# Whole adaLN block (tanh-resonance attention plus 8-expert top-2 MoE) in raw Bass with hand-placed semaphores

A Trainium2 kernel in raw Bass, reviewed for correctness before it was run.

## The reference

~~~python
import numpy as np
import jax
import jax.numpy as jnp
def _softmax(x, axis=-1):
    return jax.nn.softmax(x, axis=axis)
def _gelu(x):
    return jax.nn.gelu(x, approximate=True)
def _silu(x):
    return jax.nn.silu(x)
def _sigmoid(x):
    return jax.nn.sigmoid(x)
def _layernorm(x, axis=-1, eps=1e-05):
    m = jnp.mean(x, axis=axis, keepdims=True)
    v = jnp.var(x, axis=axis, keepdims=True)
    return (x - m) / jnp.sqrt(v + eps)
def _scatter_add(tgt, idx, src, axis=0):
    return tgt.at[idx].add(src)
def _segment_sum(src, seg, n):
    return jax.ops.segment_sum(src, seg, n)
kernel_name = 'mk_adaln_d1_jaxref_r8_98c7db'
def setup_inputs(seed: int=0):
    np.random.seed(seed)
    _w = jnp.asarray
    def _L0_attn_setup():
        import jax, jax.numpy as jnp
        import numpy as np
        DIM = 128
        HEADS = 16
        HEAD_DIM = DIM // HEADS
        COLLAPSE_THRESHOLD = 0.27
        SHARPNESS = 15.0
        LN_EPS = 1e-05
        NORM_EPS = 1e-12
        def _layernorm(x, gamma, beta):
            mu = jnp.mean(x, axis=-1, keepdims=True)
            var = jnp.mean(jnp.square(x - mu), axis=-1, keepdims=True)
            return (x - mu) * jax.lax.rsqrt(var + LN_EPS) * gamma + beta
        def _l2_normalize(x):
            n = jnp.sqrt(jnp.sum(jnp.square(x), axis=-1, keepdims=True))
            return x / jnp.maximum(n, NORM_EPS)
        key = jax.random.key(seed)
        ks = jax.random.split(key, 9)
        B, T = (2, 256)
        s = 1.0 / np.sqrt(DIM)
        sh = 1.0 / np.sqrt(HEAD_DIM)
        return {'x': jax.random.normal(ks[0], (B, T, DIM), dtype=jnp.float32), 'w_q': jax.random.normal(ks[1], (DIM, DIM), dtype=jnp.float32) * s, 'w_k': jax.random.normal(ks[2], (DIM, DIM), dtype=jnp.float32) * s, 'w_v': jax.random.normal(ks[3], (DIM, DIM), dtype=jnp.float32) * s, 'g_q': jax.random.normal(ks[4], (HEAD_DIM,), dtype=jnp.float32) * sh, 'g_k': jax.random.normal(ks[5], (HEAD_DIM,), dtype=jnp.float32) * sh, 'w_o': jax.random.normal(ks[6], (DIM, DIM), dtype=jnp.float32) * s, 'b_o': jnp.zeros((DIM,), dtype=jnp.float32), 'gamma': jnp.ones((DIM,), dtype=jnp.float32), 'beta': jnp.zeros((DIM,), dtype=jnp.float32)}
    _L0_attn_in = _L0_attn_setup()
    def _L0_ffn_setup():
        import jax, jax.numpy as jnp
        import numpy as np
        D, F, E, K = (128, 344, 8, 2)
        key = jax.random.key(seed)
        k0, k1, k2, k3, k4 = jax.random.split(key, 5)
        s = 0.02
        x = jax.random.normal(k0, (2, 64, D), jnp.float32)
        Ws = jax.random.normal(k1, (D, E), jnp.float32) * s
        bs = jnp.zeros((E,), jnp.float32)
        Wg = jax.random.normal(k2, (E, D, F), jnp.float32) * s
        Wu = jax.random.normal(k3, (E, D, F), jnp.float32) * s
        Wd = jax.random.normal(k4, (E, F, D), jnp.float32) * s
        return {'x': x, 'Ws': Ws, 'bs': bs, 'Wg': Wg, 'Wu': Wu, 'Wd': Wd}
    _L0_ffn_in = _L0_ffn_setup()
    _L0_c = _w((lambda *s: np.random.randn(*s).astype(np.float32) * 0.05)(4, 128))
    _L0_wmod = _w((lambda *s: np.random.randn(*s).astype(np.float32) * 0.05)(128, 6 * 128) * 128 ** (-0.5))
    _d = {'L0_attn_x': _L0_attn_in['x'], 'L0_attn_w_q': _L0_attn_in['w_q'], 'L0_attn_w_k': _L0_attn_in['w_k'], 'L0_attn_w_v': _L0_attn_in['w_v'], 'L0_attn_g_q': _L0_attn_in['g_q'], 'L0_attn_g_k': _L0_attn_in['g_k'], 'L0_attn_w_o': _L0_attn_in['w_o'], 'L0_attn_b_o': _L0_attn_in['b_o'], 'L0_attn_gamma': _L0_attn_in['gamma'], 'L0_attn_beta': _L0_attn_in['beta'], 'L0_ffn_Ws': _L0_ffn_in['Ws'], 'L0_ffn_bs': _L0_ffn_in['bs'], 'L0_ffn_Wg': _L0_ffn_in['Wg'], 'L0_ffn_Wu': _L0_ffn_in['Wu'], 'L0_ffn_Wd': _L0_ffn_in['Wd'], 'L0_c': _L0_c, 'L0_wmod': _L0_wmod}
    _x0 = _d['L0_attn_x']
    _d['L0_attn_x'] = jax.random.normal(jax.random.fold_in(jax.random.key(seed), 1), (4, 512, 128), dtype=_x0.dtype)
    del _x0
    return _d
def reference(L0_attn_x, L0_attn_w_q, L0_attn_w_k, L0_attn_w_v, L0_attn_g_q, L0_attn_g_k, L0_attn_w_o, L0_attn_b_o, L0_attn_gamma, L0_attn_beta, L0_ffn_Ws, L0_ffn_bs, L0_ffn_Wg, L0_ffn_Wu, L0_ffn_Wd, L0_c, L0_wmod):
    def _L0_attn_ref(x, w_q, w_k, w_v, g_q, g_k, w_o, b_o, gamma, beta):
        import jax, jax.numpy as jnp
        import numpy as np
        DIM = 128
        HEADS = 16
        HEAD_DIM = DIM // HEADS
        COLLAPSE_THRESHOLD = 0.27
        SHARPNESS = 15.0
        LN_EPS = 1e-05
        NORM_EPS = 1e-12
        def _layernorm(x, gamma, beta):
            mu = jnp.mean(x, axis=-1, keepdims=True)
            var = jnp.mean(jnp.square(x - mu), axis=-1, keepdims=True)
            return (x - mu) * jax.lax.rsqrt(var + LN_EPS) * gamma + beta
        def _l2_normalize(x):
            n = jnp.sqrt(jnp.sum(jnp.square(x), axis=-1, keepdims=True))
            return x / jnp.maximum(n, NORM_EPS)
        B, T, D = x.shape
        x_norm = _layernorm(x, gamma, beta)
        q = (x_norm @ w_q).reshape(B, T, HEADS, HEAD_DIM).transpose(0, 2, 1, 3)
        k = (x_norm @ w_k).reshape(B, T, HEADS, HEAD_DIM).transpose(0, 2, 1, 3)
        v = (x @ w_v).reshape(B, T, HEADS, HEAD_DIM).transpose(0, 2, 1, 3)
        q = _l2_normalize(q)
        k = _l2_normalize(k)
        align = jnp.einsum('bhqd,bhkd->bhqk', q, k)
        resonance = 0.5 + 0.5 * jnp.tanh((align - COLLAPSE_THRESHOLD) * SHARPNESS)
        gate_q = 0.25 + 0.75 * jax.nn.sigmoid(jnp.einsum('bhtd,d->bht', q, g_q))
        gate_k = 0.25 + 0.75 * jax.nn.sigmoid(jnp.einsum('bhtd,d->bht', k, g_k))
        modulation = resonance * gate_q[..., :, None] * gate_k[..., None, :]
        fused = jnp.einsum('bhqk,bhkd->bhqd', modulation, v)
        fused = fused.transpose(0, 2, 1, 3).reshape(B, T, HEADS * HEAD_DIM)
        return fused @ w_o + b_o
    def _L0_ffn_ref(x, Ws, bs, Wg, Wu, Wd):
        import jax, jax.numpy as jnp
        import numpy as np
        D, F, E, K = (128, 344, 8, 2)
        b, n, d = x.shape
        xt = x.reshape(-1, d)
        logits = xt @ Ws + bs
        topk_w, topk_idx = jax.lax.top_k(logits, K)
        topk_w = jax.nn.softmax(topk_w, axis=-1)
        combine = jnp.sum(jax.nn.one_hot(topk_idx, E, dtype=xt.dtype) * topk_w[..., None], axis=1)
        g = jnp.einsum('td,edf->tef', xt, Wg)
        u = jnp.einsum('td,edf->tef', xt, Wu)
        h = jax.nn.silu(g) * u
        y = jnp.einsum('tef,efd->ted', h, Wd)
        out = jnp.einsum('ted,te->td', y, combine)
        return out.reshape(b, n, d)
    x = L0_attn_x
    mod = (_silu(L0_c) @ L0_wmod).reshape(L0_c.shape[0], 6, 1, -1)
    sa, ca, ga, sb, cb, gb = (mod[:, 0], mod[:, 1], mod[:, 2], mod[:, 3], mod[:, 4], mod[:, 5])
    ga = (2 * (ga >= 0) - 1) * jnp.maximum(jnp.abs(ga), 0.25)
    gb = (2 * (gb >= 0) - 1) * jnp.maximum(jnp.abs(gb), 0.25)
    h = _layernorm(x, axis=-1) * (1 + ca) + sa
    x = x + ga * _L0_attn_ref(h, L0_attn_w_q, L0_attn_w_k, L0_attn_w_v, L0_attn_g_q, L0_attn_g_k, L0_attn_w_o, L0_attn_b_o, L0_attn_gamma, L0_attn_beta)
    h = _layernorm(x, axis=-1) * (1 + cb) + sb
    x = x + gb * _L0_ffn_ref(h, L0_ffn_Ws, L0_ffn_bs, L0_ffn_Wg, L0_ffn_Wu, L0_ffn_Wd)
    return x
_drawn_inputs = setup_inputs
def setup_inputs(seed=0):
    import zlib
    import numpy as np
    out = dict(_drawn_inputs(seed))
    spreads = {'L0_attn_b_o': (0.0, 0.587),
     'L0_attn_gamma': (1.0, 0.2),
     'L0_attn_beta': (0.0, 0.1),
     'L0_ffn_bs': (0.0, 0.8)}
    factors = {'L0_ffn_Ws': 8.0, 'L0_ffn_Wg': 8.0, 'L0_ffn_Wu': 8.0, 'L0_ffn_Wd': 8.0}
    for name, (base, spread) in spreads.items():
        noise = np.random.default_rng([zlib.crc32(name.encode()), seed]).standard_normal(out[name].shape)
        drawn = base * np.exp(spread * noise) if base else spread * noise
        out[name] = jnp.asarray(drawn.astype(out[name].dtype))
    for name, factor in factors.items():
        out[name] = (out[name] * factor).astype(out[name].dtype)
    return out
~~~

## The kernel

A first version; none has passed the check yet.

The kernel runs the whole block on one core, with five engine programs joined by explicit semaphores. All small PSUM results before the expert FFN pass through a three-bank ring `R` whose order is fixed in advance by `USE`. Attention runs four heads at a time on 32-row and 32-column tiles of TensorE, with q, k and the FFN operands split into float32r high and low parts. The preparation of batch b+1, the tail of batch b-1 and the expert weight splitting are interleaved with the attention of batch b.

~~~python
from contextlib import ExitStack
import concourse.bass as bass
from concourse import mybir
ALU = mybir.AluOpType
ACT = mybir.ActivationFunctionType
AX_X = mybir.AxisListType.X
F32 = mybir.dt.float32
F32R = mybir.dt.float32r
I32 = mybir.dt.int32
U32 = mybir.dt.uint32
P = 128
HEADS = 16
QUADS = 4
LANES = 4
THRESHOLD = 0.27
SHARPNESS = 15.0
LN_EPS = 1e-5
NORM_EPS = 1e-12
RSQRT_MAGIC = 0x5F3759DF
def adaln_block(nc, x, w_q, w_k, w_v, g_q, g_k, w_o, b_o, gamma, beta, Ws, bs, Wg, Wu, Wd, c, wmod, out):
    B, T, D = x.shape
    HD = D // HEADS
    TT = T // P
    E, _, F = Wg.shape
    FC = -(-F // P)
    FLAST = F - (FC - 1) * P
    NT = B * TT
    STEPS = QUADS * TT
    assert D == P and HD == 8 and T == TT * P and LANES * QUADS == HEADS and TT == 4
    ctx = ExitStack()
    with ctx:
        def sb(name, shape, dt=F32):
            return ctx.enter_context(nc.sbuf_tensor(name, shape, dt))
        def sem(name):
            return ctx.enter_context(nc.semaphore(name))
        tanh = sb("tanh", [P, 4, 2, T])
        wm = tanh[:, 0].rearrange("p a t -> p (a t)")[:, 0:6 * D]
        silub = tanh[:, 1].rearrange("p a t -> p (a t)")[:, 0:B * P].rearrange("p (b q) -> p b q", b=B)
        sg = tanh[:, 2, :, 0:F]
        hid = tanh[:, 3, :, 0:FC * P]
        ident = sb("ident", [P, P])
        ones = sb("ones", [P, 1])
        mhalf = sb("mhalf", [P, TT])
        tanh_bias = sb("tanh_bias", [P, 1])
        wqk = sb("wqk", [P, 2, D])
        wv = sb("wv", [P, D])
        wvp = sb("wvp", [P, D])
        wo = sb("wo", [P, D])
        ws = sb("ws", [P, E])
        bsb = sb("bsb", [P, E])
        gqk = sb("gqk", [P, 2, HD])
        gam = sb("gam", [P, 1])
        bet = sb("bet", [P, 1])
        bo = sb("bo", [P, D])
        cT = sb("cT", [P, B])
        siluc = sb("siluc", [P, B])
        mod = sb("mod", [P, B, 6, D])
        mtmp = sb("mtmp", [P, 2, D])
        gab = sb("gab", [P, B, D])
        wgh = sb("wgh", [P, E, F], F32R)
        wgl = sb("wgl", [P, E, F], F32R)
        wuh = sb("wuh", [P, E, F], F32R)
        wul = sb("wul", [P, E, F], F32R)
        wdh = sb("wdh", [P, E, FC, D], F32R)
        wdl = sb("wdl", [P, E, FC, D], F32R)
        wraw = sb("wraw", [P, 2, FC * D])
        iota8 = sb("iota8", [P, E])
        xin = sb("xin", [P, B, TT, D])
        x1 = xin
        h2T = sb("h2T", [P, TT, D])
        h2h = sb("h2h", [P, NT, P], F32R)
        h2l = sb("h2l", [P, NT, P], F32R)
        lg = sb("lg", [P, NT, E])
        st = sb("st", [P, TT, 6])
        mv = sb("mv", [P, TT, 2])
        ve = sb("ve", [P, TT])
        rstd = sb("rstd", [P, TT])
        hh = sb("hh", [P, TT, D])
        hn = sb("hn", [P, TT, D])
        hT = sb("hT", [P, TT, P])
        xnT = sb("xnT", [P, TT, P])
        qkv = sb("qkv", [P, 3, TT, D])
        sq = sb("sq", [P, 2, TT, D])
        ss = sb("ss", [P, 2 * TT * HEADS])
        yr = sb("yr", [P, 2 * TT * HEADS])
        yt = sb("yt", [P, 2 * TT * HEADS])
        qn = qkv[:, 0:2]
        ex = sb("ex", [P, 2, TT, HEADS, 2, 2, HD])
        dots = sb("dots", [P, 2, TT, HEADS])
        gt = sb("gt", [P, 2, TT, HEADS])
        gate = sb("gate", [P, 2, TT, HEADS])
        gqe = sb("gqe", [P, TT, D])
        gv = sb("gv", [P, TT, D])
        gvz = sb("gvz", [P, TT, QUADS, LANES, 32])
        QA = sb("QA", [P, QUADS, TT * P], F32R)
        KA = sb("KA", [P, QUADS, TT * P], F32R)
        GQT = sb("GQT", [P, TT * P])
        Cs = sb("Cs", [P, 1])
        fT = sb("fT", [P, TT * P])
        xb = sb("xb", [P, TT, D])
        st2 = sb("st2", [P, TT, 6])
        mv2 = sb("mv2", [P, TT, 2])
        ve2 = sb("ve2", [P, TT])
        rstd2 = sb("rstd2", [P, TT])
        h2 = sb("h2", [P, TT, D])
        topi = sb("topi", [P, NT, 8], U32)
        free = sq[:].rearrange("p a t d -> p (a t d)")
        top = free[:, 0:NT * 8].rearrange("p (t k) -> p t k", k=8)
        topf = free[:, NT * 8:NT * 16].rearrange("p (t k) -> p t k", k=8)
        wts = free[:, NT * 16:NT * 24].rearrange("p (t k) -> p t k", k=8)
        oh = free[:, NT * 24:NT * 40].rearrange("p (a t k) -> p a t k", a=2, k=8)
        w12 = free[:, NT * 40:NT * 42].rearrange("p (a t) -> p a t", a=2)
        dl = free[:, NT * 42:NT * 43]
        th = free[:, NT * 43:NT * 44]
        ytmp = sb("ytmp", [P, D])
        hTh = QA[:, 0:2, 0:FC * P].rearrange("p a (k q) -> p a k q", k=FC)
        hTl = KA[:, 0:2, 0:FC * P].rearrange("p a (k q) -> p a k q", k=FC)
        S = ctx.enter_context(nc.psum_tensor("S", [P, 2, 2, 512], F32))
        AV = ctx.enter_context(nc.psum_tensor("AV", [P, 512], F32))
        R = ctx.enter_context(nc.psum_tensor("R", [P, 3, 512], F32))
        s_c, s_wm, s_wqkv, s_small, s_bo = sem("s_c"), sem("s_wm"), sem("s_wqkv"), sem("s_small"), sem("s_bo")
        s_x = [sem(f"s_x{b}") for b in range(B)]
        s_wo = sem("s_wo")
        s_raw = [sem("s_raw0"), sem("s_raw1")]
        out_stored = sem("out_stored")
        ident_ready = sem("ident_ready")
        consts_ready = sem("consts_ready")
        silu_c_ready = sem("silu_c_ready")
        silu_b_ready = sem("silu_b_ready")
        mod_ps = sem("mod_ps")
        mod_ready = sem("mod_ready")
        wvp_ready = sem("wvp_ready")
        gab_ready = sem("gab_ready")
        dve_chain = sem("dve_chain")
        pool_chain = sem("pool_chain")
        var_ready = sem("var_ready")
        rstd_ready = sem("rstd_ready")
        hn_ready = sem("hn_ready")
        xT_ready = sem("xT_ready")
        qkv_ready = sem("qkv_ready")
        sq_ready = sem("sq_ready")
        rn_ready = sem("rn_ready")
        qn_ready = sem("qn_ready")
        prod_ready = sem("prod_ready")
        hi_ready = sem("hi_ready")
        lo_ready = sem("lo_ready")
        dots_ready = sem("dots_ready")
        gt_ready = sem("gt_ready")
        gate_ready = sem("gate_ready")
        gv_ready = sem("gv_ready")
        gqe_ready = sem("gqe_ready")
        gvz_ready = sem("gvz_ready")
        ring_full = sem("ring_full")
        ring_free = sem("ring_free")
        operand_ready = sem("operand_ready")
        scores_ready = sem("scores_ready")
        tanh_ready = sem("tanh_ready")
        av_done = sem("av_done")
        fused_ready = sem("fused_ready")
        xb_ready = sem("xb_ready")
        var2_ready = sem("var2_ready")
        rstd2_ready = sem("rstd2_ready")
        xh2_ready = sem("xh2_ready")
        h2_ready = sem("h2_ready")
        h2l_ready = sem("h2l_ready")
        split_ready = sem("split_ready")
        wsplit = sem("wsplit")
        wlo = sem("wlo")
        dl_ready = sem("dl_ready")
        th_ready = sem("th_ready")
        gu_ready = sem("gu_ready")
        silu_ready = sem("silu_ready")
        hid_ready = sem("hid_ready")
        hidT_ps = sem("hidT_ps")
        hTh_ready = sem("hTh_ready")
        hTl_ready = sem("hTl_ready")
        down_done = sem("down_done")
        y_ready = sem("y_ready")
        yo_ready = sem("yo_ready")
        xs = x.rearrange("b (p t) d -> p b t d", t=TT)
        outs = out.rearrange("b (p t) d -> p b t d", t=TT)
        NW = 2 * E
        def copies(a, u):
            e4 = ex[:, a].rearrange("p t h u v d -> p (t h) u v d")
            return (e4[:, :, 0, u], e4[:, :, 1, u]) if a == 0 else (e4[:, :, u, 0], e4[:, :, u, 1])
        block = ctx.enter_context(nc.Block())
        USE = {}
        order = []
        def use(*key):
            USE[key] = len(order)
            order.append(key)
        def start_uses(b):
            use("h", b)
            use("hn", b)
        def qkv_uses(b):
            for tt in range(TT):
                use("qkv", b, tt)
        def gate_uses(b):
            use("gate", b)
            use("csum", b)
        def operand_uses(b):
            for i in range(QUADS):
                use("q", b, i)
                use("k", b, i)
        def post_uses(b):
            use("wo", b)
            use("h2T", b)
            use("logit", b)
        for b in range(B):
            use("mod", b, 0)
            use("mod", b, 1)
        start_uses(0)
        qkv_uses(0)
        operand_uses(0)
        for b in range(B):
            if b + 1 < B:
                start_uses(b + 1)
            gate_uses(b)
            if b + 1 < B:
                qkv_uses(b + 1)
            if b >= 1:
                post_uses(b - 1)
            if b + 1 < B:
                operand_uses(b + 1)
        post_uses(B - 1)
        @block.sync
        def _(sp):
            sp.dma_start(wm[:], wmod).then_inc(s_wm, 16)
            sp.dma_start(xin[:, 0], xs[:, 0]).then_inc(s_x[0], 16)
            sp.dma_start(wqk[:, 0], w_q).then_inc(s_wqkv, 16)
            sp.dma_start(wqk[:, 1], w_k).then_inc(s_wqkv, 16)
            sp.dma_start(wv[:], w_v).then_inc(s_wqkv, 16)
            for lane in range(LANES):
                src = w_o.rearrange("(i j d) n -> j i d n", i=QUADS, j=LANES)[lane]
                for i in range(QUADS):
                    r0 = 32 * lane + HD * i
                    sp.dma_start(wo[r0:r0 + HD, :], src[i]).then_inc(s_wo, 16)
            for b in range(1, B):
                sp.dma_start(xin[:, b], xs[:, b]).then_inc(s_x[b], 16)
            sp.dma_start(bo[:], b_o.partition_broadcast(P)).then_inc(s_bo, 16)
            sp.wait_ge(consts_ready, 1)
            for n in range(3 * E):
                if n >= 2:
                    sp.wait_ge(wlo, n - 1)
                if n < NW:
                    W = Wg if n < E else Wu
                    sp.dma_start(wraw[:, n % 2, 0:F], W[n % E]).then_inc(s_raw[n % 2], 16)
                else:
                    e = n - NW
                    sp.dma_start(wraw[:, n % 2, 0:(FC - 1) * D],
                                 Wd[e, 0:(FC - 1) * P].rearrange("(k p) d -> p k d", p=P)).then_inc(s_raw[n % 2], 16)
                    sp.dma_start(wraw[0:FLAST, n % 2, (FC - 1) * D:FC * D],
                                 Wd[e, (FC - 1) * P:F]).then_inc(s_raw[n % 2], 16)
            for t in range(NT):
                sp.wait_ge(yo_ready, t + 1)
                sp.dma_start(outs[:, t // TT, t % TT], x1[:, t // TT, t % TT]).then_inc(out_stored, 16)
            sp.wait_ge(out_stored, 16 * NT)
        @block.gpsimd
        def _(pool):
            g = nc.gpsimd
            chain = [0]
            def link(ins):
                chain[0] += 1
                ins.then_inc(pool_chain, 1)
                pool.wait_ge(pool_chain, chain[0])
            link(g.memset(ident[:], 0.0))
            g.affine_select(out=ident[:], in_=ident[:], compare_op=ALU.not_equal, fill=1.0, base=0,
                            pattern=[[-1, P]], channel_multiplier=1).then_inc(ident_ready, 1)
            g.memset(mhalf[:], -0.5)
            g.memset(gvz[:], 0.0)
            g.memset(wraw[:], 0.0)
            g.memset(tanh_bias[:], -THRESHOLD * SHARPNESS)
            g.memset(ones[:], 1.0)
            g.iota(iota8[:], [[1, E]], base=0, channel_multiplier=0,
                   allow_small_or_imprecise_dtypes=True).then_inc(consts_ready, 1)
            pool.wait_ge(s_wqkv, 48)
            g.tensor_copy(wvp[:].rearrange("p (j i d) -> p i j d", j=LANES, i=QUADS),
                          wv[:].rearrange("p (i j d) -> p i j d", i=QUADS, j=LANES)).then_inc(wvp_ready, 1)
            def power(dst, src, ready, n):
                pool.wait_ge(ready, n)
                return g.tensor_tensor(dst, src, mhalf[:], ALU.pow)
            def weights(n):
                pool.wait_ge(wsplit, n + 1)
                if n < NW:
                    hi, lo = ((wgh, wgl), (wuh, wul))[n // E]
                    e = n % E
                    g.tensor_tensor(lo[:, e], wraw[:, n % 2, 0:F], hi[:, e].bitcast(F32),
                                    ALU.subtract).then_inc(wlo, 1)
                else:
                    e = n - NW
                    g.tensor_tensor(wdl[:, e].rearrange("p k d -> p (k d)"), wraw[:, n % 2],
                                    wdh[:, e].rearrange("p k d -> p (k d)").bitcast(F32),
                                    ALU.subtract).then_inc(wlo, 1)
            def norms(b):
                power(rstd[:], ve[:], var_ready, 2 * b + 1).then_inc(rstd_ready, 1)
                power(rstd[:], ve[:], var_ready, 2 * b + 2).then_inc(rstd_ready, 1)
            def squares(b):
                pool.wait_ge(ring_free, USE[("qkv", b, TT - 1)] + 1)
                if b >= 1:
                    pool.wait_ge(dots_ready, b)
                g.tensor_tensor(sq[:], qkv[:, 0:2], qkv[:, 0:2], ALU.mult).then_inc(sq_ready, 1)
            def unit_qk(b):
                pool.wait_ge(rn_ready, b + 1)
                g.tensor_tensor(qn[:].rearrange("p a t (h d) -> p (a t h) d", d=HD),
                                qkv[:, 0:2].rearrange("p a t (h d) -> p (a t h) d", d=HD),
                                yr[:].unsqueeze(2).to_broadcast([P, 2 * TT * HEADS, HD]),
                                ALU.mult).then_inc(qn_ready, 1)
                pool.wait_ge(qn_ready, b + 1)
                for a in range(2):
                    last = g.tensor_tensor(sq[:, a].rearrange("p t (h d) -> p (t h) d", d=HD),
                                           qn[:, a].rearrange("p t (h d) -> p (t h) d", d=HD),
                                           gqk[:, a].unsqueeze(1).to_broadcast([P, TT * HEADS, HD]), ALU.mult)
                last.then_inc(prod_ready, 1)
            def lo_parts(b):
                pool.wait_ge(hi_ready, b + 1)
                for a in range(2):
                    src = qn[:, a].rearrange("p t (h d) -> p (t h) d", d=HD)
                    for u in range(2):
                        hi, dst = copies(a, u)
                        last = g.tensor_tensor(dst, src, hi, ALU.subtract)
                last.then_inc(lo_ready, 1)
            def gated(b):
                pool.wait_ge(gate_ready, b + 1)
                if b >= 1:
                    pool.wait_ge(ring_full, USE[("csum", b - 1)] + 1)
                for tt in range(TT):
                    gk = gate[:, 1, tt].rearrange("p (i j) -> p j i", j=LANES)
                    last = g.tensor_tensor(gv[:, tt].rearrange("p (j i d) -> p j i d", j=LANES, d=HD),
                                           qkv[:, 2, tt].rearrange("p (j i d) -> p j i d", j=LANES, d=HD),
                                           gk.unsqueeze(3).to_broadcast([P, LANES, QUADS, HD]), ALU.mult)
                last.then_inc(gv_ready, 1)
                for tt in range(TT):
                    gq = gate[:, 0, tt].rearrange("p (i j) -> p j i", j=LANES)
                    last = g.tensor_copy(gqe[:, tt].rearrange("p (j i d) -> p j i d", j=LANES, d=HD),
                                         gq.unsqueeze(3).to_broadcast([P, LANES, QUADS, HD]))
                last.then_inc(gqe_ready, 1)
            def value_operand(b, i):
                pool.wait_ge(gv_ready, b + 1)
                if b >= 1:
                    pool.wait_ge(av_done, STEPS * (b - 1) + TT * (i + 1))
                g.tensor_copy(gvz[:, :, i, :, HD * i:HD * (i + 1)],
                              gv[:].rearrange("p t (j i d) -> p t j i d", j=LANES, d=HD)[:, :, :, i]
                              ).then_inc(gvz_ready, 1)
            def residual(b):
                if b >= 1:
                    pool.wait_ge(var2_ready, b)
                g.tensor_tensor(xb[:], xin[:, b], gab[:, b].unsqueeze(1).to_broadcast([P, TT, D]),
                                ALU.add).then_inc(xb_ready, 1)
            def modulate(b):
                pool.wait_ge(xh2_ready, b + 1)
                link(g.tensor_tensor(h2[:], h2[:], mod[:, b, 4].unsqueeze(1).to_broadcast([P, TT, D]), ALU.mult))
                g.tensor_tensor(h2[:], h2[:], mod[:, b, 3].unsqueeze(1).to_broadcast([P, TT, D]),
                                ALU.add).then_inc(h2_ready, 1)
            def h2_lo(b):
                pool.wait_ge(split_ready, b + 1)
                g.tensor_tensor(h2l[:, TT * b:TT * (b + 1)], h2T[:],
                                h2h[:, TT * b:TT * (b + 1)].bitcast(F32), ALU.subtract).then_inc(h2l_ready, 1)
            def norm2(b):
                power(rstd2[:], ve2[:], var2_ready, b + 1).then_inc(rstd2_ready, 1)
            pool.wait_ge(mod_ready, 1)
            pool.wait_ge(s_bo, 16)
            for b in range(B):
                g.tensor_tensor(gab[:, b], mod[:, b, 2], bo[:], ALU.mult).then_inc(gab_ready, 1)
            pool.wait_ge(s_small, 16 * 6)
            pool.wait_ge(gab_ready, B)
            norms(0)
            squares(0)
            unit_qk(0)
            lo_parts(0)
            gated(0)
            for i in range(QUADS):
                value_operand(0, i)
            norms(1)
            n = 0
            for b in range(B):
                more = b + 1 < B
                if b >= 1:
                    residual(b - 1)
                if more:
                    squares(b + 1)
                if b >= 1:
                    norm2(b - 1)
                if more:
                    unit_qk(b + 1)
                if b >= 1:
                    modulate(b - 1)
                if more:
                    lo_parts(b + 1)
                for _ in range(3 * E // B):
                    weights(n)
                    n += 1
                if b >= 1:
                    h2_lo(b - 1)
                if more:
                    gated(b + 1)
                    for i in range(QUADS - 1):
                        value_operand(b + 1, i)
                if b + 2 < B:
                    norms(b + 2)
                if more:
                    value_operand(b + 1, QUADS - 1)
            residual(B - 1)
            norm2(B - 1)
            modulate(B - 1)
            h2_lo(B - 1)
        @block.scalar
        def _(act):
            a = nc.scalar
            with nc.allow_non_contiguous_dma(reason="small transposed and column loads"):
                act.dma_start(cT[:], c.rearrange("b d -> d b")).then_inc(s_c, 16)
                act.dma_start(gam[:], gamma.rearrange("(d a) -> d a", a=1)).then_inc(s_small, 16)
                act.dma_start(bet[:], beta.rearrange("(d a) -> d a", a=1)).then_inc(s_small, 16)
            act.dma_start(gqk[:, 0], g_q.partition_broadcast(P)).then_inc(s_small, 16)
            act.dma_start(gqk[:, 1], g_k.partition_broadcast(P)).then_inc(s_small, 16)
            act.dma_start(ws[:], Ws).then_inc(s_small, 16)
            act.dma_start(bsb[:], bs.partition_broadcast(P)).then_inc(s_small, 16)
            act.wait_ge(s_c, 16)
            a.activation(siluc[:], cT[:], ACT.Silu).then_inc(silu_c_ready, 1)
            def gates(b):
                act.wait_ge(dots_ready, b + 1)
                if b >= 1:
                    act.wait_ge(gate_ready, b)
                a.activation(gt[:], dots[:], ACT.Tanh, scale=0.5).then_inc(gt_ready, 1)
            gates(0)
            act.wait_ge(consts_ready, 1)
            for b in range(B):
                for s in range(STEPS):
                    for pr in range(2):
                        n = 2 * (STEPS * b + s) + pr
                        act.wait_ge(scores_ready, n + 1)
                        if n >= 4:
                            act.wait_ge(av_done, (n - 4) // 2 + 1)
                        a.activation(tanh[:, n % 4], S[:, pr], ACT.Tanh, bias=tanh_bias[:, 0:1],
                                     scale=SHARPNESS).then_inc(tanh_ready, 1)
                    if s == 11 and b + 1 < B:
                        gates(b + 1)
            act.wait_ge(dl_ready, 1)
            a.activation(th, dl, ACT.Tanh, scale=0.5).then_inc(th_ready, 1)
            for n in range(NT * E):
                act.wait_ge(gu_ready, n + 1)
                if n >= 2:
                    act.wait_ge(hid_ready, n - 1)
                a.activation(sg[:, n % 2], S[:, n % 2, 0, 0:F], ACT.Silu).then_inc(silu_ready, 1)
        @block.vector
        def _(dve):
            v = nc.vector
            chain = [0]
            def link(ins):
                chain[0] += 1
                ins.then_inc(dve_chain, 1)
                dve.wait_ge(dve_chain, chain[0])
            def full(*key):
                dve.wait_ge(ring_full, USE[key] + 1)
                return R[:, USE[key] % 3]
            dve.wait_ge(silu_c_ready, 1)
            v.tensor_copy(silub, siluc[:].unsqueeze(2).to_broadcast([P, B, P])).then_inc(silu_b_ready, 1)
            for b in range(B):
                for half in range(2):
                    r = full("mod", b, half)
                    v.tensor_copy(mod[:, b, 3 * half:3 * half + 3].rearrange("p a d -> p (a d)"),
                                  r[:, 0:3 * D]).then_inc(ring_free, 1)
            dve.wait_ge(ring_free, 2 * B)
            for b in range(B):
                for half in range(2):
                    m = mod[:, b, 3 * half:3 * half + 3]
                    v.tensor_scalar(m[:, 1], m[:, 1], 1.0, None, ALU.add)
                    v.tensor_scalar(mtmp[:, 0], m[:, 2], 0.0, 0.5, ALU.is_ge, ALU.subtract)
                    link(v.scalar_tensor_tensor(mtmp[:, 1], m[:, 2], -1.0, m[:, 2], ALU.mult, ALU.max))
                    link(v.tensor_scalar(mtmp[:, 1], mtmp[:, 1], 0.25, 2.0, ALU.max, ALU.mult))
                    last = v.tensor_tensor(m[:, 2], mtmp[:, 0], mtmp[:, 1], ALU.mult)
                    if b == B - 1 and half == 1:
                        last.then_inc(mod_ready, 1)
                    else:
                        link(last)
            def stats(src, st, mv, ve, var_sem):
                for tt in range(TT):
                    last = v.bn_stats(st[:, tt], src[:, tt])
                link(last)
                for tt in range(TT):
                    last = v.bn_aggr(mv[:, tt], st[:, tt])
                link(last)
                v.tensor_scalar(ve[:], mv[:, :, 1], LN_EPS, None, ALU.add).then_inc(var_sem, 1)
            def normalize(dst, src, mv, rstd, ready, n):
                dve.wait_ge(ready, n)
                for tt in range(TT):
                    last = v.tensor_scalar(dst[:, tt], src[:, tt], mv[:, tt, 0:1], rstd[:, tt:tt + 1],
                                           ALU.subtract, ALU.mult)
                return last
            def prep_norms(b):
                dve.wait_ge(s_x[b], 16)
                dve.wait_ge(mod_ready, 1)
                stats(xin[:, b], st, mv, ve, var_ready)
                if b >= 1:
                    dve.wait_ge(ring_full, USE[("hn", b - 1)] + 1)
                link(normalize(hh, xin[:, b], mv, rstd, rstd_ready, 2 * b + 1))
                link(v.tensor_tensor(hh[:], hh[:], mod[:, b, 1].unsqueeze(1).to_broadcast([P, TT, D]), ALU.mult))
                link(v.tensor_tensor(hh[:], hh[:], mod[:, b, 0].unsqueeze(1).to_broadcast([P, TT, D]), ALU.add))
                stats(hh, st, mv, ve, var_ready)
                normalize(hn, hh, mv, rstd, rstd_ready, 2 * b + 2).then_inc(hn_ready, 1)
            def prep_xT(b):
                dve.wait_ge(s_small, 96)
                r = full("h", b)
                if b >= 1:
                    dve.wait_ge(ring_full, USE[("qkv", b - 1, TT - 1)] + 1)
                v.tensor_copy(hT[:].rearrange("p t d -> p (t d)"), r[:]).then_inc(ring_free, 1)
                r = full("hn", b)
                v.tensor_scalar(xnT[:].rearrange("p t d -> p (t d)"), r[:], gam[:, 0:1], bet[:, 0:1], ALU.mult,
                                ALU.add).then_inc(ring_free, 1)
            def prep_qkv(b):
                if b >= 1:
                    dve.wait_ge(gv_ready, b)
                for tt in range(TT):
                    r = full("qkv", b, tt)
                    v.tensor_copy(qkv[:, :, tt], r[:, 0:3 * D].rearrange("p (a d) -> p a d", a=3)
                                  ).then_inc(ring_free, 1)
            def prep_rn(b):
                dve.wait_ge(sq_ready, b + 1)
                link(v.tensor_reduce(ss[:], sq[:].rearrange("p a t (h d) -> p (a t h) d", d=HD), AX_X, ALU.add))
                link(v.tensor_scalar(ss[:], ss[:], NORM_EPS * NORM_EPS, None, ALU.max))
                link(v.tensor_scalar(yt[:].bitcast(I32), ss[:].bitcast(I32), 1, None, ALU.arith_shift_right))
                if b >= 1:
                    dve.wait_ge(qn_ready, b)
                link(v.tensor_scalar(yr[:].bitcast(I32), yt[:].bitcast(I32), -1.0, float(RSQRT_MAGIC),
                                     ALU.mult, ALU.add))
                for it in range(3):
                    link(v.tensor_tensor(yt[:], yr[:], yr[:], ALU.mult))
                    link(v.tensor_tensor(yt[:], yt[:], ss[:], ALU.mult))
                    link(v.tensor_scalar(yt[:], yt[:], -0.5, 1.5, ALU.mult, ALU.add))
                    last = v.tensor_tensor(yr[:], yr[:], yt[:], ALU.mult)
                    if it < 2:
                        link(last)
                last.then_inc(rn_ready, 1)
            def prep_hi(b):
                dve.wait_ge(qn_ready, b + 1)
                if b >= 1:
                    dve.wait_ge(ring_full, USE[("k", b - 1, QUADS - 1)] + 1)
                for a in range(2):
                    src = qn[:, a].rearrange("p t (h d) -> p (t h) d", d=HD)
                    for u in range(2):
                        last = v.tensor_copy(copies(a, u)[0].bitcast(F32R), src)
                last.then_inc(hi_ready, 1)
                dve.wait_ge(prod_ready, b + 1)
                v.tensor_reduce(dots[:].rearrange("p a t h -> p (a t h)"),
                                sq[:].rearrange("p a t (h d) -> p (a t h) d", d=HD), AX_X, ALU.add
                                ).then_inc(dots_ready, 1)
            def prep_gates(b):
                dve.wait_ge(gt_ready, b + 1)
                if b >= 1:
                    dve.wait_ge(gqe_ready, b)
                v.tensor_scalar(gate[:, 0], gt[:, 0], 0.375, 0.625, ALU.mult, ALU.add)
                v.tensor_scalar(gate[:, 1], gt[:, 1], 0.1875, 0.3125, ALU.mult, ALU.add).then_inc(gate_ready, 1)
            def prep_gqt(b):
                r = full("gate", b)
                v.tensor_copy(GQT[:], r[:]).then_inc(ring_free, 1)
                r = full("csum", b)
                v.tensor_copy(Cs[:], r[:, 0:1]).then_inc(ring_free, 1)
            def prep_operands(b, i):
                if b >= 1:
                    dve.wait_ge(scores_ready, 2 * (STEPS * (b - 1) + TT * (i + 1)))
                r = full("q", b, i)
                v.tensor_copy(QA[:, i], r[:]).then_inc(ring_free, 1)
                r = full("k", b, i)
                v.tensor_copy(KA[:, i], r[:]).then_inc(ring_free, 1)
            def fuse(b):
                dve.wait_ge(av_done, STEPS * (b + 1))
                if b >= 1:
                    dve.wait_ge(ring_full, USE[("wo", b - 1)] + 1)
                dve.wait_ge(ring_free, USE[("csum", b)] + 1)
                v.scalar_tensor_tensor(fT[:], AV[:], Cs[:, 0:1], GQT[:], ALU.add, ALU.mult).then_inc(fused_ready, 1)
            def post_x1(b):
                r = full("wo", b)
                dve.wait_ge(xb_ready, b + 1)
                v.tensor_tensor(x1[:, b], r[:].rearrange("p (t d) -> p t d", t=TT),
                                mod[:, b, 2].unsqueeze(1).to_broadcast([P, TT, D]), ALU.mult).then_inc(ring_free, 1)
                dve.wait_ge(ring_free, USE[("wo", b)] + 1)
                link(v.tensor_tensor(x1[:, b], x1[:, b], xb[:], ALU.add))
                stats(x1[:, b], st2, mv2, ve2, var2_ready)
            def post_norm(b):
                if b >= 1:
                    dve.wait_ge(ring_full, USE[("h2T", b - 1)] + 1)
                normalize(h2, x1[:, b], mv2, rstd2, rstd2_ready, b + 1).then_inc(xh2_ready, 1)
            def post_h2(b):
                r = full("h2T", b)
                if b >= 1:
                    dve.wait_ge(h2l_ready, b)
                v.tensor_copy(h2T[:].rearrange("p t d -> p (t d)"), r[:]).then_inc(ring_free, 1)
                dve.wait_ge(ring_free, USE[("h2T", b)] + 1)
                v.tensor_copy(h2h[:, TT * b:TT * (b + 1)], h2T[:]).then_inc(split_ready, 1)
                r = full("logit", b)
                v.tensor_tensor(lg[:, TT * b:TT * (b + 1)], r[:, 0:TT * E].rearrange("p (t e) -> p t e", e=E),
                                bsb[:].unsqueeze(1).to_broadcast([P, TT, E]), ALU.add).then_inc(ring_free, 1)
            def weights(n):
                dve.wait_ge(s_raw[n % 2], raw_count(n))
                if n < NW:
                    hi = (wgh, wuh)[n // E]
                    v.tensor_copy(hi[:, n % E], wraw[:, n % 2, 0:F]).then_inc(wsplit, 1)
                else:
                    v.tensor_copy(wdh[:, n - NW].rearrange("p k d -> p (k d)"), wraw[:, n % 2]).then_inc(wsplit, 1)
            def raw_count(n):
                return 16 * sum(1 if m < NW else 2 for m in range(n % 2, n + 1, 2))
            n = 0
            prep_norms(0)
            prep_xT(0)
            prep_qkv(0)
            prep_rn(0)
            prep_hi(0)
            prep_gates(0)
            for i in range(QUADS):
                prep_operands(0, i)
            prep_norms(1)
            dve.wait_ge(consts_ready, 1)
            for b in range(B):
                more = b + 1 < B
                if b >= 1:
                    fuse(b - 1)
                if more:
                    prep_xT(b + 1)
                prep_gqt(b)
                if more:
                    prep_qkv(b + 1)
                if b >= 1:
                    post_x1(b - 1)
                if more:
                    prep_rn(b + 1)
                if b >= 1:
                    post_norm(b - 1)
                if more:
                    prep_hi(b + 1)
                if b >= 1:
                    post_h2(b - 1)
                for _ in range(3 * E // B):
                    weights(n)
                    n += 1
                if more:
                    prep_gates(b + 1)
                    for i in range(QUADS - 1):
                        prep_operands(b + 1, i)
                if b + 2 < B:
                    prep_norms(b + 2)
                if more:
                    prep_operands(b + 1, QUADS - 1)
            fuse(B - 1)
            post_x1(B - 1)
            post_norm(B - 1)
            post_h2(B - 1)
            dve.wait_ge(ring_free, len(order))
            for t in range(NT):
                last = v.max(top[:, t], lg[:, t])
            link(last)
            for t in range(NT):
                last = v.max_index(topi[:, t], top[:, t], lg[:, t])
            link(last)
            v.tensor_tensor(dl, top[:, :, 0], top[:, :, 1], ALU.subtract).then_inc(dl_ready, 1)
            link(v.tensor_copy(topf, topi[:]))
            dve.wait_ge(th_ready, 1)
            v.tensor_scalar(w12[:, 0], th, 0.5, 0.5, ALU.mult, ALU.add)
            link(v.tensor_scalar(w12[:, 1], th, -0.5, 0.5, ALU.mult, ALU.add))
            for k in range(2):
                link(v.tensor_tensor(oh[:, k], iota8[:].unsqueeze(1).to_broadcast([P, NT, E]),
                                     topf[:, :, k:k + 1].to_broadcast([P, NT, E]), ALU.is_equal))
                link(v.tensor_tensor(oh[:, k], oh[:, k], w12[:, k].unsqueeze(2).to_broadcast([P, NT, E]), ALU.mult))
            link(v.tensor_tensor(wts, oh[:, 0], oh[:, 1], ALU.add))
            def finish(t):
                dve.wait_ge(down_done, E * (t + 1))
                y = R[:, t % 2, 0:D]
                x1t = x1[:, t // TT, t % TT]
                link(v.tensor_tensor(ytmp[:], y, mod[:, t // TT, 5], ALU.mult))
                v.tensor_tensor(x1t, ytmp[:], x1t, ALU.add).then_inc(yo_ready, 1)
            link(v.memset(hid[:, :, F:FC * P], 0.0))
            N = NT * E
            for n in range(N + 1):
                if n < N:
                    t, e = n // E, n % E
                    dve.wait_ge(silu_ready, n + 1)
                    if n >= 2:
                        dve.wait_ge(hidT_ps, n - 1)
                    v.scalar_tensor_tensor(hid[:, n % 2, 0:F], sg[:, n % 2], wts[:, t, e:e + 1], S[:, n % 2, 1, 0:F],
                                           ALU.mult, ALU.mult).then_inc(hid_ready, 1)
                if n >= 1:
                    m = n - 1
                    dve.wait_ge(hidT_ps, m + 1)
                    if m >= 2:
                        dve.wait_ge(down_done, m - 1)
                    ps = (AV, R[:, 2])[m % 2]
                    v.tensor_copy(hTh[:, m % 2].rearrange("p k d -> p (k d)"), ps[:, 0:FC * P]).then_inc(hTh_ready, 1)
                    dve.wait_ge(hTh_ready, m + 1)
                    v.tensor_tensor(hTl[:, m % 2].rearrange("p k d -> p (k d)"), ps[:, 0:FC * P],
                                    hTh[:, m % 2].rearrange("p k d -> p (k d)").bitcast(F32),
                                    ALU.subtract).then_inc(hTl_ready, 1)
                    if m % E == 2 and m >= E:
                        finish(m // E - 1)
            finish(NT - 1)
        @block.tensor
        def _(pe):
            mm = nc.tensor.matmul
            def claim(*key):
                n = USE[key]
                if n >= 3:
                    pe.wait_ge(ring_free, n - 2)
                return R[:, n % 3]
            pe.wait_ge(silu_b_ready, 1)
            pe.wait_ge(s_wm, 16)
            for b in range(B):
                for half in range(2):
                    r = claim("mod", b, half)
                    mm(r[:, 0:3 * D], silub[:, b], wm[:, 3 * half * D:3 * (half + 1) * D], start=True,
                       stop=True).then_inc(ring_full, 1)
            def transposes(key, src):
                r = claim(*key)
                for tt in range(TT):
                    last = nc.tensor.transpose(r[:, tt * P:(tt + 1) * P], src(tt), ident[:])
                last.then_inc(ring_full, 1)
            def prep_x(b):
                pe.wait_ge(hn_ready, b + 1)
                transposes(("h", b), lambda tt: hh[:, tt])
                transposes(("hn", b), lambda tt: hn[:, tt])
            def prep_qkv(b, tt):
                r = claim("qkv", b, tt)
                pe.wait_ge(ring_free, USE[("hn", b)] + 1)
                mm(r[:, 0:2 * D], xnT[:, tt], wqk[:].rearrange("p a d -> p (a d)"), start=True, stop=True)
                mm(r[:, 2 * D:3 * D], hT[:, tt], wvp[:], start=True, stop=True).then_inc(ring_full, 1)
            def prep_gate(b):
                pe.wait_ge(gqe_ready, b + 1)
                transposes(("gate", b), lambda tt: gqe[:, tt])
                r = claim("csum", b)
                for tt in range(TT):
                    last = mm(r[:, 0:1], gv[:, tt], ones[:], start=tt == 0, stop=tt == TT - 1)
                last.then_inc(ring_full, 1)
            def prep_operand(b, i):
                pe.wait_ge(lo_ready, b + 1)
                for name, a in (("q", 0), ("k", 1)):
                    transposes((name, b, i), lambda tt: ex[:, a, tt, 4 * i:4 * i + 4].rearrange(
                        "p h u v d -> p (h u v d)"))
            def scores(b, s):
                i, kt = s // TT, s % TT
                if kt == 0:
                    pe.wait_ge(ring_free, USE[("k", b, i)] + 1)
                for pr in range(2):
                    n = 2 * (STEPS * b + s) + pr
                    if n >= 2:
                        pe.wait_ge(tanh_ready, n - 1)
                    for u in range(2):
                        r0 = 32 * (2 * pr + u)
                        last = mm(S[:, pr, u], KA[r0:r0 + 32, i, kt * P:(kt + 1) * P], QA[r0:r0 + 32, i, :],
                                  start=True, stop=True)
                    last.then_inc(scores_ready, 1)
            def values(b, s):
                i, kt = s // TT, s % TT
                if s == 0 and b >= 1:
                    pe.wait_ge(fused_ready, b)
                if kt == 0:
                    pe.wait_ge(gvz_ready, QUADS * b + i + 1)
                for lane in range(LANES):
                    n = 2 * (STEPS * b + s) + lane // 2
                    pe.wait_ge(tanh_ready, n + 1)
                    last = mm(AV[32 * lane:32 * lane + 32, :], gvz[:, kt, i, lane], tanh[:, n % 4, lane % 2],
                              start=s == 0, stop=s == STEPS - 1)
                last.then_inc(av_done, 1)
            def post(b, part):
                if part == 0:
                    pe.wait_ge(fused_ready, b + 1)
                    r = claim("wo", b)
                    for tt in range(TT):
                        last = mm(r[:, tt * P:(tt + 1) * P], fT[:, tt * P:(tt + 1) * P], wo[:], start=True, stop=True)
                    last.then_inc(ring_full, 1)
                elif part == 1:
                    pe.wait_ge(h2_ready, b + 1)
                    transposes(("h2T", b), lambda tt: h2[:, tt])
                else:
                    r = claim("logit", b)
                    pe.wait_ge(ring_free, USE[("h2T", b)] + 1)
                    for tt in range(TT):
                        last = mm(r[:, tt * E:(tt + 1) * E], h2T[:, tt], ws[:], start=True, stop=True)
                    last.then_inc(ring_full, 1)
            pe.wait_ge(ident_ready, 1)
            prep_x(0)
            pe.wait_ge(wvp_ready, 1)
            for tt in range(TT):
                prep_qkv(0, tt)
            pe.wait_ge(consts_ready, 1)
            for i in range(QUADS):
                prep_operand(0, i)
            for b in range(B):
                more = b + 1 < B
                for s in range(STEPS):
                    scores(b, s)
                    if s > 0:
                        values(b, s - 1)
                    elif b > 0:
                        values(b - 1, STEPS - 1)
                    if s == 0 and more:
                        prep_x(b + 1)
                    if s == 1:
                        prep_gate(b)
                    if s in (2, 3) and more:
                        prep_qkv(b + 1, 2 * s - 4)
                        prep_qkv(b + 1, 2 * s - 3)
                    if b >= 1 and s in (5, 8, 9):
                        pe.wait_ge(s_wo, 16 * HEADS)
                        post(b - 1, (5, 8, 9).index(s))
                    if more and s in (12, 13, 14):
                        prep_operand(b + 1, s - 12)
                if more:
                    prep_operand(b + 1, QUADS - 1)
            values(B - 1, STEPS - 1)
            for part in range(3):
                post(B - 1, part)
            pe.wait_ge(h2l_ready, B)
            pe.wait_ge(tanh_ready, 2 * B * STEPS)
            pe.wait_ge(ring_free, len(order))
            pe.wait_ge(wlo, 3 * E)
            def up(n):
                t, e = n // E, n % E
                if n >= 2:
                    pe.wait_ge(hid_ready, n - 1)
                G, U = S[:, n % 2, 0, 0:F], S[:, n % 2, 1, 0:F]
                mm(G, h2h[:, t], wgh[:, e], start=True, stop=False)
                mm(G, h2h[:, t], wgl[:, e], start=False, stop=False)
                mm(U, h2h[:, t], wuh[:, e], start=True, stop=False)
                mm(U, h2h[:, t], wul[:, e], start=False, stop=False)
                mm(G, h2l[:, t], wgh[:, e], start=False, stop=True)
                mm(U, h2l[:, t], wuh[:, e], start=False, stop=True).then_inc(gu_ready, 1)
            def turn(n):
                pe.wait_ge(hid_ready, n + 1)
                if n >= 2:
                    pe.wait_ge(hTl_ready, n - 1)
                ps = (AV, R[:, 2])[n % 2]
                for k in range(FC):
                    last = nc.tensor.transpose(ps[:, k * P:(k + 1) * P], hid[:, n % 2, k * P:(k + 1) * P], ident[:])
                last.then_inc(hidT_ps, 1)
            def down(n):
                t, e = n // E, n % E
                pe.wait_ge(hTl_ready, n + 1)
                if e == 0 and t >= 2:
                    pe.wait_ge(yo_ready, t - 1)
                y = R[:, t % 2, 0:D]
                for k in range(FC):
                    rows = P if k < FC - 1 else FLAST
                    hi, lo = hTh[0:rows, n % 2, k], hTl[0:rows, n % 2, k]
                    mm(y, hi, wdh[0:rows, e, k], start=e == 0 and k == 0, stop=False)
                    mm(y, hi, wdl[0:rows, e, k], start=False, stop=False)
                    last = mm(y, lo, wdh[0:rows, e, k], start=False, stop=e == E - 1 and k == FC - 1)
                last.then_inc(down_done, 1)
            N = NT * E
            for n in range(N + 2):
                if n < N:
                    up(n)
                if 1 <= n <= N:
                    turn(n - 1)
                if n >= 2:
                    down(n - 2)
_INS = ["x", "w_q", "w_k", "w_v", "g_q", "g_k", "w_o", "b_o", "gamma", "beta"]
_FFN = ["Ws", "bs", "Wg", "Wu", "Wd"]
def kernel(**inputs):
    import numpy as np
    import concourse.bacc as bacc
    from concourse.bass_utils import run_bass_kernel_spmd
    nc = bacc.Bacc("TRN2", target_bir_lowering=False, num_devices=1)
    names = ["L0_attn_" + n for n in _INS] + ["L0_ffn_" + n for n in _FFN] + ["L0_c", "L0_wmod"]
    arrays, args = {}, []
    for name in names:
        a = np.ascontiguousarray(inputs[name])
        arrays[f"in_{name}"] = a
        args.append(nc.dram_tensor(f"in_{name}", a.shape, mybir.dt.from_np(a.dtype), kind="ExternalInput").ap())
    out = nc.dram_tensor("out_x", arrays["in_L0_attn_x"].shape, F32, kind="ExternalOutput").ap()
    adaln_block(nc, *args, out)
    r = run_bass_kernel_spmd(nc, [arrays], core_ids=[0])
    return r.results[0]["out_x"]
~~~

## The check

The check is the build for the chip, then a run in the instruction-level simulator with its race detector on. The run must end, and the outputs must be finite and agree with the reference within bounds. The ways it can end:

A. it passes
B. a data race: two accesses to the same memory (SBUF, PSUM or DRAM) that nothing orders, a PSUM bank conflict among them
C. a semaphore race: a wait that different increments can meet, or an increment or clear that is not ordered with a wait and can change what the wait sees
D. deadlock or hang: instructions wait on each other for ever, whether the build finds the cycle, the simulator stops, or the run times out
E. NaN or inf turns up in an output or on the way
F. wrong values: finite, but they differ from the reference by more than the check allows
G. a read of memory that was never written or still holds another tile's data, or an access out of bounds
H. the build refuses the kernel: no space, an operand or instruction that the hardware rules do not allow, or a check of the builder such as low-precision accumulation
I. the chip stops the program with an error

## The review, before the run

**Ring `R`.** PE claims and DVE consumption must both follow `USE`. For b=1 the PE order is h2, hn2 (s=0), gate1, csum1 (s=1), qkv2 (s=2,3), wo0/h2T0/logit0 (s=5,8,9), then the operands of batch 2. The DVE loop consumes the same sequence. There are 84 uses, with exactly one `ring_full` and one `ring_free` each. `claim` waits `ring_free >= n-2`, which is right for three slots.

**Deadlock.**
- Pool reaches `norms(b+2)` after `value_operand(b+1,2)`, which needs `av_done >= 16b+12`. PE gives that at s=12 and needs nothing from `prep_norms(b+2)` before then.
- `value_operand(b+1,3)` waits for `16b+16`, met at s=0 of the next batch. It sits after `norms`, so DVE is not held.
- ACT at s=11 waits for `dots_ready`. DVE's `prep_hi(b+1)` needs only PE steps up to s=5.
- `fuse(b-1)` waits for `values(b-1,15)`, which PE issues before the `prep_x` claims. No cycle found.

**Scores and values.**
- `S[:, pr]` is rewritten after `tanh_ready >= n-1`.
- `tanh[:, n%4]` is rewritten after `av_done >= (n-4)//2+1`.
- AV restarts only after `fused_ready`. Its four starts lie in four different quadrants, so none clears another's written-bits.
- Each score row tile keeps its own bank.

**In-place and reused SBUF.**
- `wm` and `silub` inside `tanh` are dead before scores begin.
- `x1 = xin` is written after `xb_ready`.
- `qkv` is rewritten after `gv_ready`, which follows every Pool reader.
- `GQT` is rewritten after the gate ring entry, which PE issues after waiting on `fused_ready`.
- `sq` becomes top-k scratch after `dots` of the last batch.
- `hTh`/`hTl` over `QA`/`KA` come after the last `av_done`.
- The same-engine DVE and Pool read-after-write pairs traced are closed by `link` or by a wait on the engine's own semaphore.

**DMA semaphores.** Totals are 48, 96 and 256 for `s_wqkv`, `s_small` and `s_wo`. `s_raw` has one weight outstanding per parity, because SP waits `wlo >= n-1`. `raw_count` counts two DMAs for `Wd`.

**FFN.**
- G and U use separate banks.
- `turn` uses AV and `R[:,2]`, while the down sums use `R[:,0:2]`.
- `yo_ready >= t-1` guards reuse of the y bank.
- `hid` padding is cleared before the transposes.
- `wraw` rows above 88 in the third chunk were zeroed or loaded earlier, so nothing unwritten is read.

**Numerics.**
- The key gate's 0.1875/0.3125 carries the 0.5 of the resonance, and `Cs` supplies its constant term.
- q as [hi,hi,lo,lo] against k as [hi,lo,hi,lo] gives all four products.
- Three Newton steps suffice for the shift-based rsqrt. The rounding of the integer subtraction only perturbs the first guess.
- Top-2 softmax through tanh of half the difference is exact algebra, and the logits use full fp32.
- The head permutation agrees between `wvp`, `gv`, `gqe` and the `wo` rows.

**Space.** SBUF sums to about 210,470 bytes per partition, against about 208 KiB (the Trainium skill, "SBUF — State Buffer": 224 KiB less 16 KiB of scratch). That is tight, but small padding fits. PSUM uses 4+1+3 = 8 banks.

**Least trusted: acceptance by the builder.**
- The `Wd` load pairs a `[128, 256]` destination with a `[128, 2, 128]` source. The element counts agree, but the shapes do not.
- Operands and outputs start at partition 96 with no explicit tile position. The Trainium skill ("TensorE: Matmul & The Clock Gate") lists 96 as a legal start.
- Pool `ALU.pow`, float32r outputs from Pool, and `ACT.Silu` depend on the tools.

No code line shows any of these to be refused.

Chances: A 60%, B 7%, C 2%, D 4%, E 2%, F 6%, G 2%, H 16%, I 1%.

Forecast: A

## The result

The version passed the check.

## Why

The run establishes that the build, the race detector and the numeric comparison all accept this version. What follows is read from the code.

**Ring `R`.** `USE` holds 8 + 8 + 16 + 8 + 32 + 12 = 84 entries. `claim` waits `pe.wait_ge(ring_free, n - 2)`, so entry n-3, the last user of that bank, is already copied out. `full` waits for exactly `USE[key] + 1`. This works because PE and DVE both walk the entries in the recorded order.

Suppose DVE ran `post_x1(b - 1)` before `prep_qkv(b + 1)`. PE issues `wo` at step 5, after the fourth qkv entry at step 3. DVE would wait for `wo`, while PE's fourth qkv claim would wait for DVE to free the first. That would be a deadlock (not run).

**Scores.** `S[:, pr]` is rewritten after `pe.wait_ge(tanh_ready, n - 1)`, so activation n-2 has finished reading it. Row tile `2 * pr + u` always writes its own bank `S[:, pr, u]`, so different row tiles never share one.

**Tanh slots.** ACT waits `(n - 4) // 2 + 1` on `av_done`. For n = 4 and 5 this is 1, which covers slots 0 and 1, read by step 0. For n = 6 it is 2. One less would name the step before the slot's last reader and would lean on TensorE's program order, which issues that reader before the scores that ACT also waits for (not run).

**AV.** The next batch waits `pe.wait_ge(fused_ready, b)` at `s == 0`. The four `start=s == 0` matmuls lie in separate 32-partition quadrants, so none clears another lane's written-bits. Each `gvz` lane fills eight of its 32 columns per `i` and is zero elsewhere, so the sums over `i` stay apart.

**`ex`.** `prep_hi` waits for `("k", b - 1, QUADS - 1)`, the last transpose that reads it. DVE has already waited for the same entry in `prep_operands(b - 1, QUADS - 1)`, so here the wait repeats a guard that DVE's program order already gives.

**FFN.** `turn` waits `hTl_ready` at n-1, so both reads of the shared bank are done. `hTh` and `hTl` are rewritten after `down_done` reaches m-1. The y bank of tile t is reused after `yo_ready` reaches t-1, the finish of tile t-2. The sum over eight experts stays open in `R[:, t % 2]`, while the transposes use `AV` and `R[:, 2]`.

**DMA counts.** `wait_ge(wlo, n - 1)` leaves one weight in flight per `wraw` half. `raw_count` charges two DMAs for each `Wd`.

**Numbers.** q is laid out as hi, hi, lo, lo and k as hi, lo, hi, lo, so one 32-row contraction forms all four products. The key gate's 0.1875 and 0.3125 carry the resonance factor 0.5, and `Cs` adds its constant part. The `wo` rows `32 * lane + HD * i` match the (j i d) order of `wvp`.

**Build.** Declared tiles total 210,468 bytes per partition, and they fitted. The builder also took the `[128, 256]` destination paired with the `[128, 2, 128]` source, and operands starting at partition 96.

**Not settled.** One passing run does not show that each wait is needed, or how much numeric margin remains. No version with a part left out is shown.

## On a chip

A simulator pass leaves open whether Pool's `ALU.pow`, the float32r rounding and the `Tanh` and `Silu` tables give the same values on silicon; nothing shown settles that. The Trainium skill, "PSUM — Partial Sum Buffer", says that two row tiles writing one bank and quadrant at once raise a collision error; the code avoids this by giving each score row tile its own bank, but no chip run is shown.

## The review in hindsight

The forecast was right. The deciding work was matching PE's claim order and DVE's consumption order against `USE`, then checking reuse waits with numbers, such as `(n-4)//2+1` and `yo_ready >= t-1`. The space count also held: its 210,470 bytes is within two of the exact sum.

The largest doubt, 16% on H, rested on the `Wd` shapes, partition 96 and tool-dependent operations. The review named them, found no code line against them, and kept A ahead; the build accepted all of them.

There is one real gap. Several reused buffers were passed over or folded into a general sentence: `ex`, `hh`/`hn`, `hT`/`xnT` and `gv`/`gqe`. Each has its guard in the code, for example `dve.wait_ge(ring_full, USE[("k", b - 1, QUADS - 1)] + 1)` for `ex` and `USE[("csum", b - 1)]` for `gv` and `gqe`, but the review did not quote them.

The remark that `value_operand(b+1,3)` comes after `norms` so that DVE is not held concerns delay. Counting the ring claims shows PE could still reach `values(b,15)` with the two swapped, so that placement is not what prevents a deadlock.

## What to carry to other kernels

When several engines share a small PSUM ring, list the uses once and compare the producer's program order, the consumer's program order and the slot wait against that list, entry by entry. For every reused buffer, find its last reader and check that the rewriting engine waits on that reader's own increment, or on one that cannot come before that reader has finished, working the index out for the first two reuses. Concurrent row tiles on TensorE should not write the same bank and quadrant; the score matmuls here avoid this by writing separate banks.
